# A change to a kernel

A Trainium2 kernel in Tile for eight cores. Each change is traced through the code before it is run; then its result is given, and at the end why.

## The inputs

From the reference program:

~~~python
kernel_name = 'mk_recurrent_d1_jaxref_r4_5c5fb3'
~~~

The reference program's inputs, by name, type and shape, before any split over the cores:

~~~text
L0_attn_x: bfloat16 [32, 512, 256]
L0_attn_x_proj_w: bfloat16 [64, 256]
L0_attn_dt_proj_w: bfloat16 [256, 32]
L0_attn_dt_proj_b: bfloat16 [256]
L0_attn_A_log: bfloat16 [256, 16]
L0_attn_D: bfloat16 [256]
L0_attn_x_proj_b_w: bfloat16 [64, 256]
L0_attn_dt_proj_b_w: bfloat16 [256, 32]
L0_attn_dt_proj_b_b: bfloat16 [256]
L0_attn_A_b_log: bfloat16 [256, 16]
L0_attn_D_b: bfloat16 [256]
L0_ffn_Wp1: bfloat16 [256, 128]
L0_ffn_bp1: bfloat16 [128]
L0_ffn_Wp2: bfloat16 [128, 8]
L0_ffn_bp2: bfloat16 [8]
L0_ffn_W1: bfloat16 [8, 256, 512]
L0_ffn_b1: bfloat16 [8, 512]
L0_ffn_W2: bfloat16 [8, 512, 256]
L0_ffn_b2: bfloat16 [8, 256]
L0_ffn_Wo: bfloat16 [256, 256]
L0_ffn_bo: bfloat16 [256]
~~~

## The kernel

This version passes the check below.

~~~python
import concourse.bass as bass
import concourse.tile as tile
from concourse import mybir
from concourse.kernels.custom_comms.mesh import tile_mesh_allgather_device
F32 = mybir.dt.float32
BF = mybir.dt.bfloat16
ACTF = mybir.ActivationFunctionType
ALU = mybir.AluOpType
ET = mybir.EngineType
NB, L, DI, NS, R = 4, 512, 256, 16, 32
P = "L0_attn_"
Q = "L0_ffn_"
LA = 12
CBN = 4
def input_shard_spec():
    return {"L0_attn_x": (("core_a", "core_b", "hbm"), None, None)}
def is_b(b, k, s):
    if b == 0 and k == 0 and s < 8:
        return False
    if b == 3 and k == 1 and s >= NS - 3:
        return False
    return s % 2 == 1
def kernel(tc, ins, outs):
    nc = tc.nc
    x_in, out = ins[P + "x"], outs[0]
    V, S, G, T, SY = nc.vector, nc.scalar, nc.gpsimd, nc.tensor, nc.sync
    from contextlib import ExitStack
    with ExitStack() as st:
        cst = st.enter_context(tc.sbuf_pool(name="cst", bufs=1))
        wk = st.enter_context(tc.sbuf_pool(name="wk", bufs=2))
        hp = st.enter_context(tc.sbuf_pool(name="hp", bufs=5))
        dgp = st.enter_context(tc.sbuf_pool(name="dgp", bufs=4))
        drp = st.enter_context(tc.tile_pool(name="drp", bufs=1, space=bass.MemoryType.DRAM))
        bxp = st.enter_context(tc.psum_pool(name="bxp", bufs=2))
        yp = st.enter_context(tc.psum_pool(name="yp", bufs=1))
        mp = st.enter_context(tc.psum_pool(name="mp", bufs=2))
        st.enter_context(tc.manual_schedule(engines={ET.PE, ET.Activation, ET.DVE, ET.Pool}))
        def ps(shape, dt=F32):
            return mp.tile(shape, dt, name="m", tag="m")
        xs = [cst.tile([128, 4, DI], BF, name="x%d" % b) for b in range(NB)]
        def ldx(b):
            SY.dma_start(out=xs[b][:], in_=x_in[b, :, :].rearrange("(j p) d -> p j d", p=128))
        xl = cst.tile([4, DI], BF, name="xl")
        pw = cst.tile([64, 2, DI], BF, name="pw")
        dtw = cst.tile([128, 2, 2, R], BF, name="dtw")
        al = cst.tile([128, 2, 2, NS], BF, name="al")
        dsm = cst.tile([128, 2, 2, 2], BF, name="dsm")
        wp1 = cst.tile([128, 2, 128], BF, name="wp1")
        wp2 = cst.tile([128, 8], BF, name="wp2")
        bp1 = cst.tile([128, 1], BF, name="bp1")
        bp2 = cst.tile([1, 8], BF, name="bp2")
        wo = cst.tile([128, 2, DI], BF, name="wo")
        bo = cst.tile([1, DI], BF, name="bo")
        ldx(0)
        S.dma_start(out=xl[:], in_=x_in[:, L - 1, :])
        names = (("dt_proj_w", "A_log", "D", "dt_proj_b"), ("dt_proj_b_w", "A_b_log", "D_b", "dt_proj_b_b"))
        S.dma_start(out=pw[:, 0, :], in_=ins[P + "x_proj_w"][:, :])
        SY.dma_start(out=dtw[:, :, 0, :], in_=ins[P + names[0][0]][:, :].rearrange("(h p) r -> p h r", p=128))
        S.dma_start(out=pw[:, 1, :], in_=ins[P + "x_proj_b_w"][:, :])
        SY.dma_start(out=dtw[:, :, 1, :], in_=ins[P + names[1][0]][:, :].rearrange("(h p) r -> p h r", p=128))
        S.dma_start(out=wp1[:], in_=ins[Q + "Wp1"][:, :].rearrange("(h p) d -> p h d", p=128))
        for k, (a, b_, c, d_) in enumerate(names):
            SY.dma_start(out=dsm[:, 1, k, :], in_=ins[P + d_][:].rearrange("(h p) -> p h", p=128))
        SY.dma_start(out=bp1[:], in_=ins[Q + "bp1"][:].unsqueeze(1))
        for k, (a, b_, c, d_) in enumerate(names):
            SY.dma_start(out=al[:, :, k, :], in_=ins[P + b_][:, :].rearrange("(h p) r -> p h r", p=128))
        SY.dma_start(out=wp2[:], in_=ins[Q + "Wp2"][:, :])
        SY.dma_start(out=bp2[:], in_=ins[Q + "bp2"][:].unsqueeze(0))
        for k, (a, b_, c, d_) in enumerate(names):
            SY.dma_start(out=dsm[:, 0, k, :], in_=ins[P + c][:].rearrange("(h p) -> p h", p=128))
        for b in range(1, NB):
            ldx(b)
        SY.dma_start(out=wo[:], in_=ins[Q + "Wo"][:, :].rearrange("(h p) d -> p h d", p=128))
        SY.dma_start(out=bo[:], in_=ins[Q + "bo"][:].unsqueeze(0))
        ones = cst.tile([128, 128], BF, name="ones")
        ident = cst.tile([128, 128], BF, name="ident")
        identf = cst.tile([128, 128], F32, name="identf")
        mhalf = cst.tile([128, 4], F32, name="mhalf")
        mvx = cst.tile([128, NB + 1, 4, 2], F32, name="mvx")
        rsx = cst.tile([128, NB + 1, 4], F32, name="rsx")
        pre = cst.tile([128, 1], F32, name="pre")
        V.memset(ones[:], 1.0)
        V.memset(mhalf[:], -0.5)
        V.memset(mvx[:], 1.0)
        S.activation(pre[:], mhalf[:, 0:1], ACTF.Gelu)
        G.affine_select(out=ident[:], in_=ones[:], pattern=[[1, 128]], compare_op=ALU.is_equal, fill=0.0, base=0, channel_multiplier=-1)
        G.tensor_copy(identf[:], ident[:])
        at = [cst.tile([128, 1025], BF, name="a%d" % i) for i in range(LA)]
        for t in at:
            G.memset(t[:, 0:1025:512], 0.0)
        def stats(b, js):
            bs = [wk.tile([128, 6], F32, name="bs", bufs=6) for _ in js]
            for q, j in zip(bs, js):
                V.bn_stats(q[:], xs[b][:, j, :])
            for q, j in zip(bs, js):
                V.bn_aggr(mvx[:, b, j, :], q[:])
        def rstd(b, n=4):
            v = wk.tile([128, 4], F32, name="ve")
            V.tensor_scalar(v[:, 0:n], mvx[:, b, 0:n, 1], 1e-5, None, ALU.add)
            G.tensor_tensor(rsx[:, b, 0:n], v[:, 0:n], mhalf[:, 0:n], ALU.pow)
        xn = {}
        def norm(b, j):
            if j == 0:
                xn[b] = wk.tile([128, 4, DI], BF, name="xn", tag="t2", bufs=3)
            V.tensor_scalar(xn[b][:, j, :], xs[b][:, j, :], mvx[:, b, j, 0:1], rsx[:, b, j:j + 1], ALU.subtract, ALU.mult)
        xnT = [cst.tile([128, 2, 512], BF, name="xnT%d" % b) for b in range(NB)]
        def tpose_pe(b):
            m = ps([128, 2, 4, 128], BF)
            for j in range(4):
                for h in range(2):
                    T.transpose(m[:, h, j, :], xn[b][:, j, h * 128:h * 128 + 128], ident[:])
            return m[:].rearrange("p h j t -> p h (j t)")
        Wd = [[cst.tile([128, 2, DI], BF, name="Wd%d%d" % (k, q)) for q in range(2)] for k in range(2)]
        pbT = cst.tile([128, 2, 64], BF, name="pbT")
        BC = [cst.tile([128, 4, 64], BF, name="BC%d" % b) for b in range(NB)]
        de = [[cst.tile([128, 2, 512], F32, name="de%d%d" % (b, k)) for k in range(2)] for b in range(NB)]
        uT = [[cst.tile([128, 4, DI], BF, name="uT%d%d" % (b, k)) for k in range(2)] for b in range(NB)]
        CTd = [drp.tile([32, 512], BF, name="CTd%d" % b) for b in range(NB)]
        dsf = cst.tile([128, 2, 2, 2], F32, name="dsf")
        gt = [cst.tile([128, 4, DI], BF, name="gt%d" % b) for b in range(NB)]
        def bc_pe(b):
            m = ps([128, 4, 64])
            for j in range(4):
                for h in range(2):
                    T.matmul(m[:, j, :], xnT[b][:, h, j * 128:j * 128 + 128], pbT[:, h, :], start=(h == 0), stop=(h == 1))
            return m
        def sp_pe(b, k, h):
            m = ps([128, 512])
            for q in range(2):
                for hi in range(2):
                    T.matmul(m[:], Wd[k][q][:, hi, h * 128:h * 128 + 128], xnT[b][:, hi, :], start=(q == 0 and hi == 0), stop=(q == 1 and hi == 1))
            return m
        def sp_act(m, b, k, h):
            S.activation(de[b][k][:, h, :], m[:], ACTF.Softplus, bias=dsf[:, 1, k, h:h + 1])
        def utr_pe(u):
            m = ps([128, 2, 4, 128], BF)
            for h in range(2):
                for j in range(4):
                    T.transpose(m[:, h, j, :], u[:, h, j * 128:j * 128 + 128], ident[:])
            return m
        def ut_out(b, k):
            return uT[b][k][:].rearrange("p j (h d) -> p h j d", h=2)
        def ct_pe(b):
            m = ps([32, 512])
            for h in range(2):
                T.matmul(m[:], pbT[:, h, 32:64], xnT[b][:, h, :], start=(h == 0), stop=(h == 1))
            return m
        def ct_act(m, b):
            ct = wk.tile([32, 512], BF, name="ct")
            S.activation(ct[:], m[:], ACTF.Copy)
            SY.dma_start(out=CTd[b][:], in_=ct[:])
        LR = NB
        bsl = wk.tile([128, 6], F32, name="bs", bufs=6)
        V.bn_stats(bsl[:4], xl[:])
        V.bn_aggr(mvx[:4, LR, 0, :], bsl[:4])
        rstd(LR, 1)
        stats(0, range(4))
        rstd(0)
        xln = cst.tile([4, DI], F32, name="xln")
        V.tensor_scalar(xln[:], xl[:], mvx[:4, LR, 0, 0:1], rsx[:4, LR, 0:1], ALU.subtract, ALU.mult)
        for q in range(10):
            m = ps([128, 128])
            for j in range(4):
                T.matmul(m[:], ones[:], ones[:], start=(j == 0), stop=(j == 3))
        m = ps([128, 2, 2, 32], BF)
        for h in range(2):
            for k in range(2):
                T.transpose(m[:, h, k, :], pw[32:64, k, h * 128:h * 128 + 128], ident[32:64, 32:64], tile_position=(32, 0))
        S.activation(pbT[:].rearrange("p h (q k s) -> p h k q s", q=2, k=2)[:, 0], m[:, 0].rearrange("p k (q s) -> p k q s", q=2), ACTF.Copy)
        S.activation(pbT[:].rearrange("p h (q k s) -> p h k q s", q=2, k=2)[:, 1], m[:, 1].rearrange("p k (q s) -> p k q s", q=2), ACTF.Copy)
        m = ps([32, 2, 2, 128], BF)
        for k in range(2):
            for h in range(2):
                T.transpose(m[:, k, h, :], dtw[:, h, k, :], ident[:])
        dtwT = cst.tile([32, 2, DI], BF, name="dtwT")
        S.activation(dtwT[:].rearrange("p k (h d) -> p k h d", h=2), m[:], ACTF.Copy)
        mw = []
        for k in range(2):
            m = ps([128, 2, DI])
            for hi in range(2):
                T.matmul(m[:, hi, :], pw[0:32, k, hi * 128:hi * 128 + 128], dtwT[:, k, :], start=True, stop=True)
            S.activation(Wd[k][0][:], m[:], ACTF.Copy)
            mw.append(m)
        G.tensor_copy(dsf[:, 1], dsm[:, 1])
        wp1f = cst.tile([128, 2, 128], F32, name="wp1f")
        G.tensor_copy(wp1f[:], wp1[:])
        bp1f = cst.tile([128, 1], F32, name="bp1f")
        G.tensor_copy(bp1f[:], bp1[:])
        V.tensor_tensor(Wd[0][1][:], mw[0][:], Wd[0][0][:], ALU.subtract)
        for j in range(4):
            norm(0, j)
        mt = tpose_pe(0)
        S.activation(xnT[0][:, 0, :], mt[:, 0, :], ACTF.Copy)
        V.tensor_copy(xnT[0][:, 1, :], mt[:, 1, :])
        V.tensor_tensor(Wd[1][1][:], mw[1][:], Wd[1][0][:], ALU.subtract)
        m = ps([128, 2, 4])
        for h in range(2):
            T.transpose(m[:, h, :], xln[:, h * 128:h * 128 + 128], identf[:4, :4])
        xlT = cst.tile([128, 2, 4], F32, name="xlT")
        V.tensor_copy(xlT[:], m[:])
        m = ps([128, 4])
        for h in range(2):
            T.matmul(m[:], wp1f[:, h, :], xlT[:, h, :], start=(h == 0), stop=(h == 1))
        gl = cst.tile([128, 4], F32, name="gl")
        S.activation(gl[:], m[:], ACTF.Gelu, bias=bp1f[:, 0:1])
        u = wk.tile([128, 2, 512], BF, name="u", tag="t2", bufs=3)
        sp_act(sp_pe(0, 0, 0), 0, 0, 0)
        V.tensor_tensor(u[:, 0], de[0][0][:, 0, :], xnT[0][:, 0, :], ALU.mult)
        sp_act(sp_pe(0, 0, 1), 0, 0, 1)
        V.tensor_tensor(u[:, 1], de[0][0][:, 1, :], xnT[0][:, 1, :], ALU.mult)
        mb = bc_pe(0)
        V.tensor_copy(BC[0][:], mb[:])
        mu = utr_pe(u)
        for h in range(2):
            V.tensor_copy(ut_out(0, 0)[:, h], mu[:, h])
        sp_act(sp_pe(0, 1, 0), 0, 1, 0)
        sp_act(sp_pe(0, 1, 1), 0, 1, 1)
        aneg = cst.tile([128, 2, 2, NS], F32, name="aneg")
        S.activation(aneg[:], al[:], ACTF.Exp)
        V.tensor_scalar(aneg[:], aneg[:], -1.0, None, ALU.mult)
        rt = {"W": {}}
        def consts():
            wp2f = cst.tile([128, 8], F32, name="wp2f")
            V.tensor_copy(wp2f[:], wp2[:])
            bp2f = cst.tile([1, 8], F32, name="bp2f")
            V.tensor_copy(bp2f[:], bp2[:])
            m = ps([1, 4, 8])
            for b in range(NB):
                T.matmul(m[:, b, :], gl[:, b:b + 1], wp2f[:], start=True, stop=True)
            V.tensor_copy(dsf[:, 0], dsm[:, 0])
            dsum = cst.tile([128, 2], F32, name="dsum")
            V.tensor_tensor(dsum[:], dsf[:, 0, 0, :], dsf[:, 0, 1, :], ALU.add)
            diagd = cst.tile([128, 2, 128], BF, name="diagd")
            for h in range(2):
                V.tensor_scalar(diagd[:, h, :], ident[:], dsum[:, h:h + 1], None, ALU.mult)
            rt["diagd"] = diagd
            yield
            lg = cst.tile([1, 4, 8], F32, name="lg")
            V.tensor_tensor(lg[:], m[:], bp2f[:].unsqueeze(1).to_broadcast([1, 4, 8]), ALU.add)
            mx = cst.tile([1, 4, 8], F32, name="mx")
            ix = cst.tile([1, 4, 8], mybir.dt.uint32, name="ix")
            for b in range(NB):
                V.max_with_indices(mx[:, b, :], ix[:, b, :], lg[:, b, :])
            rt["ix"] = ix
            bos = cst.tile([1, DI], BF, name="bos")
            V.tensor_scalar(bos[:], bo[:], 0.3, None, ALU.mult)
            rt["bos"] = bos
            yield
        def wload(b):
            e = nc.sync.value_load(rt["ix"][0:1, b, 0:1], min_val=0, max_val=7)
            w1 = wk.tile([128, 2, 512], BF, name="w1", bufs=3)
            w2 = wk.tile([128, 4, DI], BF, name="w2", bufs=3)
            b1 = cst.tile([128, 4], BF, name="b1_%d" % b)
            b2 = cst.tile([128, 2], BF, name="b2_%d" % b)
            SY.dma_start(out=w1[:], in_=ins[Q + "W1"][bass.ds(e, 1), :, :].rearrange("e (h p) f -> p (e h) f", p=128))
            SY.dma_start(out=w2[:], in_=ins[Q + "W2"][bass.ds(e, 1), :, :].rearrange("e (h p) f -> p (e h) f", p=128))
            SY.dma_start(out=b1[:], in_=ins[Q + "b1"][bass.ds(e, 1), :].rearrange("e (h p) -> p (e h)", p=128))
            SY.dma_start(out=b2[:], in_=ins[Q + "b2"][bass.ds(e, 1), :].rearrange("e (h p) -> p (e h)", p=128))
            b1f = cst.tile([128, 4], F32, name="b1f_%d" % b)
            b2f = cst.tile([128, 2], F32, name="b2f_%d" % b)
            rt["W"][b] = (w1, w2, b1f, b2f, b1, b2)
        hold = [False]
        state_done = set()
        def pipe(items):
            prev = None
            for pe, post in items:
                if prev:
                    prev[1](prev[0])
                prev = (pe(), post)
                yield
            prev[1](prev[0])
        def ut_items(b, k):
            u = wk.tile([128, 2, 512], BF, name="u", tag="t2", bufs=3)
            G.tensor_tensor(u[:], de[b][k][:], xnT[b][:], ALU.mult)
            return (lambda: utr_pe(u), lambda m: S.activation(ut_out(b, k), m[:], ACTF.Copy))
        def late_u(b, k):
            it = ut_items(b, k)
            yield
            yield
            yield from pipe([it])
        def background():
            yield from consts()
            u01 = ut_items(0, 1)
            for b in range(3):
                wload(b)
            yield from pipe([(lambda: ct_pe(0), lambda m: ct_act(m, 0))])
            yield
            yield from pipe([u01])
            for b in range(1, NB):
                stats(b, (0, 1))
                yield
                stats(b, (2, 3))
                yield
                rstd(b)
                yield
                if b > 1:
                    yield from tpc(b - 1)
                norm(b, 0)
                norm(b, 1)
                yield
                norm(b, 2)
                norm(b, 3)
                yield
            yield from tpc(NB - 1)
            hold[0] = True
            its = []
            for b in range(1, NB):
                for k in range(2):
                    for h in range(2):
                        its.append((lambda b=b, k=k, h=h: sp_pe(b, k, h), lambda m, b=b, k=k, h=h: sp_act(m, b, k, h)))
            yield from pipe(its)
            hold[0] = False
            state_done.add("de")
            yield
            yield from late_u(1, 0)
            for b in range(NB):
                yield from ffn(b)
                if b < NB - 1:
                    yield from late_u(b + 1, 1)
                if b < NB - 2:
                    yield from late_u(b + 2, 0)
        def tpc(b):
            def post(m):
                S.activation(xnT[b][:], m, ACTF.Copy)
            def bcpost(m):
                S.activation(BC[b][:], m[:], ACTF.Copy)
            yield from pipe([(lambda: tpose_pe(b), post)])
            yield from pipe([(lambda: bc_pe(b), bcpost), (lambda: ct_pe(b), lambda m: ct_act(m, b))])
        def ffn(b):
            if b == 1:
                wload(3)
            w1, w2, b1f, b2f, b1, b2 = rt["W"][b]
            G.tensor_copy(b1f[:], b1[:])
            G.tensor_scalar(b2f[:], b2[:], 0.3, 1.0, ALU.mult, ALU.mult)
            yield
            h1 = wk.tile([128, 4, 512], BF, name="h1", bufs=1)
            rr = wk.tile([128, 2, 512], BF, name="rr")
            def up(f):
                m = ps([128, 512])
                for h in range(2):
                    T.matmul(m[:], w1[:, h, f * 128:f * 128 + 128], xnT[b][:, h, :], start=(h == 0), stop=(h == 1))
                return m
            def down(q):
                m = ps([128, 512])
                for f in range(4):
                    T.matmul(m[:], w2[:, f, q * 128:q * 128 + 128], h1[:, f, :], start=(f == 0), stop=(f == 3))
                return m
            def gate_pe(i):
                m = ps([128, 2, DI])
                for jj in range(2):
                    j = i * 2 + jj
                    for q in range(2):
                        T.matmul(m[:, jj, :], rr[:, q, j * 128:j * 128 + 128], wo[:, q, :], start=(jj == 0 and q == 0), stop=False)
                    T.matmul(m[:, jj, :], ones[0:1, :], rt["bos"][:], start=False, stop=False)
                    for h in range(2):
                        T.matmul(m[:, jj, h * 128:h * 128 + 128], xnT[b][:, h, j * 128:j * 128 + 128], ident[:], start=False, stop=(jj == 1 and h == 1))
                return m
            tz = {}
            def gate_act(m, i):
                mm = m[:].rearrange("p a d -> p (a d)")
                th = wk.tile([128, 512], BF, name="th", tag="t1", bufs=6)
                zb = wk.tile([128, 512], BF, name="zb", tag="t1", bufs=6)
                S.activation(th[:], mm, ACTF.Tanh, scale=0.5)
                S.activation(zb[:], mm, ACTF.Copy)
                tz[i] = (th, zb)
            def gate_pool(i):
                th, zb = tz[i]
                go = gt[b][:, i * 2:i * 2 + 2, :].rearrange("p a d -> p (a d)")
                G.tensor_tensor(th[:], th[:], zb[:], ALU.mult)
                G.tensor_tensor(go, th[:], zb[:], ALU.add)
            hold[0] = True
            yield from pipe([(lambda f=f: up(f), lambda m, f=f: S.activation(h1[:, f, :], m[:], ACTF.Gelu, bias=b1f[:, f:f + 1])) for f in range(4)])
            hold[0] = False
            yield
            yield from pipe([(lambda q=q: down(q), lambda m, q=q: S.activation(rr[:, q, :], m[:], ACTF.Identity, scale=0.3, bias=b2f[:, q:q + 1])) for q in range(2)])
            yield
            yield from pipe([(lambda i=i: gate_pe(i), lambda m, i=i: gate_act(m, i)) for i in range(2)])
            yield
            gate_pool(0)
            yield
            yield
            gate_pool(1)
            yield
            state_done.add(b)
        units = [(b, k, s) for b in range(NB) for k in range(2) for s in range(NS)]
        n = len(units)
        bx_t, h_t, hT_t, pr_t, dgB, dgC, cbt, ys = {}, {}, {}, {}, {}, {}, {}, {}
        ep = [0]
        def exp():
            i = ep[0]
            b, k, s = units[i]
            o = 0 if k else 1
            for h in range(2):
                S.activation(at[i % LA][:, h * 512 + 1:h * 512 + 512], de[b][k][:, h, o:o + 511], ACTF.Exp, scale=aneg[:, h, k, s:s + 1])
            ep[0] += 1
        def pump(i, most):
            c = 0
            while ep[0] < n and ep[0] <= i + 1:
                exp()
                c += 1
            if hold[0]:
                return
            while ep[0] < n and ep[0] < i + LA and c < most and (ep[0] < 32 or "de" in state_done):
                exp()
                c += 1
        def diag(b, c, nm):
            d = dgp.tile([128, 4, 128], BF, name=nm)
            G.affine_select(out=d[:], in_=BC[b][:, :, c:c + 1].to_broadcast([128, 4, 128]), pattern=[[0, 4], [1, 128]], compare_op=ALU.is_equal, fill=0.0, base=0, channel_multiplier=-1)
            return d
        def mkB(i):
            if i < n:
                b, k, s = units[i]
                dgB[i] = diag(b, k * 16 + s, "dgB")
        def mkC(i):
            if i < n and not is_b(*units[i]):
                b, k, s = units[i]
                dgC[i] = diag(b, 32 + k * 16 + s, "dgC")
        def loadC(i):
            if i >= n or not is_b(*units[i]):
                return
            b, k, s = units[i]
            q = s // (2 * CBN)
            if (b, k, q) not in cbt:
                t = dgp.tile([128, CBN, 512], BF, name="cb", bufs=2)
                r0 = k * 16 + q * 2 * CBN
                src = CTd[b][r0 + 1:r0 + 2 * CBN:2, :]
                SY.dma_start(out=t[:], in_=src.unsqueeze(0).to_broadcast([128, CBN, 512]))
                cbt[b, k, q] = t
        def bx(i):
            if i >= n:
                return
            b, k, s = units[i]
            m = bxp.tile([128, 2, 512], F32, name="bx")
            bx_t[i] = m
            for h in range(2):
                for j in range(4):
                    T.matmul(m[:, h, j * 128:j * 128 + 128], uT[b][k][:, j, h * 128:h * 128 + 128], dgB[i][:, j, :], start=True, stop=True)
        def scan(i):
            b, k, s = units[i]
            h_t[i] = hp.tile([128, 1024], BF, name="h")
            x = bx_t[i][:].rearrange("p h t -> p (h t)")
            if k:
                V.tensor_tensor_scan(h_t[i][:][:, ::-1], at[i % LA][:, 1:1025][:, ::-1], x[:, ::-1], 0.0, ALU.mult, ALU.add)
            else:
                V.tensor_tensor_scan(h_t[i][:], at[i % LA][:, 0:1024], x, 0.0, ALU.mult, ALU.add)
        def tr(i):
            if is_b(*units[i]):
                return
            hT_t[i] = ps([128, 8, 128], BF)
            for j in range(8):
                T.transpose(hT_t[i][:, j, :], h_t[i][:, j * 128:j * 128 + 128], ident[:])
        def post(i):
            b, k, s = units[i]
            if is_b(b, k, s):
                p = hp.tile([128, 2, 512], BF, name="pr", bufs=3)
                c = cbt[b, k, s // (2 * CBN)][:, (s % (2 * CBN)) // 2, :]
                G.tensor_tensor(p[:], h_t[i][:].rearrange("p (h t) -> p h t", h=2), c.unsqueeze(1).to_broadcast([128, 2, 512]), ALU.mult)
                pr_t[i] = p
            else:
                t = hp.tile([128, 2, 4, 128], BF, name="hT", bufs=3)
                S.activation(t[:].rearrange("p h j d -> p (h j) d"), hT_t[i][:], ACTF.Copy)
                hT_t[i] = t
        def yinit(b):
            for q in range(2):
                ys[b, q] = yp.tile([128, 2, DI], F32, name="y%d" % q)
                for jj in range(2):
                    for h in range(2):
                        t0 = (q * 2 + jj) * 128
                        T.matmul(ys[b, q][:, jj, h * 128:h * 128 + 128], xnT[b][:, h, t0:t0 + 128], rt["diagd"][:, h, :], start=(jj == 0 and h == 0), stop=False)
        left = {b: n // NB for b in range(NB)}
        def cm(i):
            b, k, s = units[i]
            if left[b] == n // NB:
                yinit(b)
            left[b] -= 1
            for j in range(4):
                y = ys[b, j // 2][:, j % 2, :]
                stop = (left[b] == 0 and j % 2 == 1)
                if is_b(b, k, s):
                    for h in range(2):
                        T.matmul(y[:, h * 128:h * 128 + 128], pr_t[i][:, h, j * 128:j * 128 + 128], ident[:], start=False, stop=stop and h == 1)
                else:
                    T.matmul(y.rearrange("p (h d) -> p h d", h=2), dgC[i][:, j, :], hT_t[i][:, :, j, :], start=False, stop=stop)
        def final(b, q, eng):
            tmp = wk.tile([128, 512], F32, name="tmp")
            V.scalar_tensor_tensor(tmp[:], ys[b, q][:].rearrange("p a d -> p (a d)"), 0.5, gt[b][:, q * 2:q * 2 + 2, :].rearrange("p a d -> p (a d)"), ALU.mult, ALU.mult)
            og = wk.tile([128, 512], BF, name="og", tag="t1", bufs=6)
            eng.tensor_tensor(og[:], tmp[:], xs[b][:, q * 2:q * 2 + 2, :].rearrange("p a d -> p (a d)"), ALU.add)
            return og
        def gather(b, q, og):
            ev = wk.tile([128, 8, 512], BF, name="ev")
            tile_mesh_allgather_device(tc, ev[:], og[:], "R p f -> S p R f", replica_groups=[list(range(8))])
            for hf in range(2):
                SY.dma_start(out=out[:, :, :].rearrange("(r q) (j p) d -> q j p r d", q=4, p=128)[b, q * 2 + hf], in_=ev[:, :, hf * 256:hf * 256 + 256])
        exp()
        exp()
        for i in range(4):
            mkB(i)
        mkC(0)
        bx(0)
        bx(1)
        bg = background()
        post_ops = {}
        fin = {}
        pend = []
        for i in range(n):
            for f in post_ops.pop(i, []):
                f()
            mkB(i + 4)
            mkC(i + 1)
            loadC(i + 5)
            next(bg, None)
            if is_b(*units[i]) or 0 not in state_done:
                next(bg, None)
            pump(i, 2)
            scan(i)
            tr(i)
            bx(i + 2)
            pend.append((i + (3 if is_b(*units[i]) else 2), i))
            for e in [e for e in pend if e[0] <= i]:
                cm(e[1])
                pend.remove(e)
            post(i)
            b = units[i][0]
            if i % 32 == 31 and b < NB - 1:
                for q in range(2):
                    post_ops.setdefault(i + 4, []).append(lambda b=b, q=q: fin.__setitem__((b, q), final(b, q, G)))
                    post_ops.setdefault(i + 7 + 4 * q, []).append(lambda b=b, q=q: gather(b, q, fin[b, q]))
        for e in pend:
            cm(e[1])
        for _ in bg:
            raise AssertionError("background work left")
        b = NB - 1
        for q in range(2):
            gather(b, q, final(b, q, V))
~~~

## The check

Each version is built for the chip and then run in the instruction-level simulator with its race detector on. The run must end, and the outputs must be finite and agree with the reference within bounds. A version can fail by a data race, a semaphore race, a deadlock, NaN or inf, wrong values, a read of memory that it has not written, or a refusal by the build. The simulator fills memory that was never written with NaN and refuses most reads of bytes that still belong to an earlier tile. Tile gives a tile its slot at its first write; tiles of one tag take their slots in the order in which the code first writes them, while other ready work may be reordered; a deadlock over slots is found when the kernel is built.

## Change 1, to the kernel above

~~~diff
--- before.py
+++ after.py
@@ -10,16 +10,15 @@
 NB, L, DI, NS, R = 4, 512, 256, 16, 32
 P = "L0_attn_"
 Q = "L0_ffn_"
-LA = 12
-CBN = 4
+LA = 11
 def input_shard_spec():
     return {"L0_attn_x": (("core_a", "core_b", "hbm"), None, None)}
 def is_b(b, k, s):
-    if b == 0 and k == 0 and s < 8:
+    if b == 0 and k == 0 and s < 9:
         return False
-    if b == 3 and k == 1 and s >= NS - 3:
+    if b == NB - 1 and k == 1 and s >= NS - 3:
         return False
-    return s % 2 == 1
+    return s % 3 != 0
 def kernel(tc, ins, outs):
     nc = tc.nc
     x_in, out = ins[P + "x"], outs[0]
@@ -59,11 +58,11 @@
         S.dma_start(out=pw[:, 1, :], in_=ins[P + "x_proj_b_w"][:, :])
         SY.dma_start(out=dtw[:, :, 1, :], in_=ins[P + names[1][0]][:, :].rearrange("(h p) r -> p h r", p=128))
         S.dma_start(out=wp1[:], in_=ins[Q + "Wp1"][:, :].rearrange("(h p) d -> p h d", p=128))
-        for k, (a, b_, c, d_) in enumerate(names):
-            SY.dma_start(out=dsm[:, 1, k, :], in_=ins[P + d_][:].rearrange("(h p) -> p h", p=128))
         SY.dma_start(out=bp1[:], in_=ins[Q + "bp1"][:].unsqueeze(1))
         for k, (a, b_, c, d_) in enumerate(names):
             SY.dma_start(out=al[:, :, k, :], in_=ins[P + b_][:, :].rearrange("(h p) r -> p h r", p=128))
+        for k, (a, b_, c, d_) in enumerate(names):
+            SY.dma_start(out=dsm[:, 1, k, :], in_=ins[P + d_][:].rearrange("(h p) -> p h", p=128))
         SY.dma_start(out=wp2[:], in_=ins[Q + "Wp2"][:, :])
         SY.dma_start(out=bp2[:], in_=ins[Q + "bp2"][:].unsqueeze(0))
         for k, (a, b_, c, d_) in enumerate(names):
@@ -72,6 +71,12 @@
             ldx(b)
         SY.dma_start(out=wo[:], in_=ins[Q + "Wo"][:, :].rearrange("(h p) d -> p h d", p=128))
         SY.dma_start(out=bo[:], in_=ins[Q + "bo"][:].unsqueeze(0))
+        zt = wk.tile([128, 4, 512], BF, name="h1", bufs=1)
+        G.memset(zt[:], 0.0)
+        img = [drp.tile([16, 65536], BF, name="img%d" % k) for k in range(2)]
+        for k in (1, 0):
+            for q in range(4):
+                SY.dma_start(out=img[k][q * 4:q * 4 + 4, :].rearrange("c (p f) -> p c f", p=128), in_=zt[:])
         ones = cst.tile([128, 128], BF, name="ones")
         ident = cst.tile([128, 128], BF, name="ident")
         identf = cst.tile([128, 128], F32, name="identf")
@@ -82,7 +87,7 @@
         V.memset(ones[:], 1.0)
         V.memset(mhalf[:], -0.5)
         V.memset(mvx[:], 1.0)
-        S.activation(pre[:], mhalf[:, 0:1], ACTF.Gelu)
+        S.activation(pre[:], mhalf[:, 0:1], ACTF.Exp)
         G.affine_select(out=ident[:], in_=ones[:], pattern=[[1, 128]], compare_op=ALU.is_equal, fill=0.0, base=0, channel_multiplier=-1)
         G.tensor_copy(identf[:], ident[:])
         at = [cst.tile([128, 1025], BF, name="a%d" % i) for i in range(LA)]
@@ -149,6 +154,10 @@
             ct = wk.tile([32, 512], BF, name="ct")
             S.activation(ct[:], m[:], ACTF.Copy)
             SY.dma_start(out=CTd[b][:], in_=ct[:])
+        def warm(n):
+            m = ps([128, 128])
+            for j in range(n):
+                T.matmul(m[:], ones[:], ones[:], start=(j == 0), stop=(j == n - 1))
         LR = NB
         bsl = wk.tile([128, 6], F32, name="bs", bufs=6)
         V.bn_stats(bsl[:4], xl[:])
@@ -158,22 +167,23 @@
         rstd(0)
         xln = cst.tile([4, DI], F32, name="xln")
         V.tensor_scalar(xln[:], xl[:], mvx[:4, LR, 0, 0:1], rsx[:4, LR, 0:1], ALU.subtract, ALU.mult)
-        for q in range(10):
-            m = ps([128, 128])
-            for j in range(4):
-                T.matmul(m[:], ones[:], ones[:], start=(j == 0), stop=(j == 3))
+        warm(30)
         m = ps([128, 2, 2, 32], BF)
         for h in range(2):
             for k in range(2):
                 T.transpose(m[:, h, k, :], pw[32:64, k, h * 128:h * 128 + 128], ident[32:64, 32:64], tile_position=(32, 0))
-        S.activation(pbT[:].rearrange("p h (q k s) -> p h k q s", q=2, k=2)[:, 0], m[:, 0].rearrange("p k (q s) -> p k q s", q=2), ACTF.Copy)
-        S.activation(pbT[:].rearrange("p h (q k s) -> p h k q s", q=2, k=2)[:, 1], m[:, 1].rearrange("p k (q s) -> p k q s", q=2), ACTF.Copy)
+        for h in range(2):
+            S.activation(pbT[:].rearrange("p h (q k s) -> p h k q s", q=2, k=2)[:, h], m[:, h].rearrange("p k (q s) -> p k q s", q=2), ACTF.Copy)
         m = ps([32, 2, 2, 128], BF)
         for k in range(2):
             for h in range(2):
                 T.transpose(m[:, k, h, :], dtw[:, h, k, :], ident[:])
         dtwT = cst.tile([32, 2, DI], BF, name="dtwT")
         S.activation(dtwT[:].rearrange("p k (h d) -> p k h d", h=2), m[:], ACTF.Copy)
+        wp1f = cst.tile([128, 2, 128], F32, name="wp1f")
+        S.activation(wp1f[:], wp1[:], ACTF.Copy)
+        bp1f = cst.tile([128, 1], F32, name="bp1f")
+        S.activation(bp1f[:], bp1[:], ACTF.Copy)
         mw = []
         for k in range(2):
             m = ps([128, 2, DI])
@@ -181,17 +191,13 @@
                 T.matmul(m[:, hi, :], pw[0:32, k, hi * 128:hi * 128 + 128], dtwT[:, k, :], start=True, stop=True)
             S.activation(Wd[k][0][:], m[:], ACTF.Copy)
             mw.append(m)
+        aneg = cst.tile([128, 2, 2, NS], F32, name="aneg")
+        S.activation(aneg[:], al[:], ACTF.Exp)
         G.tensor_copy(dsf[:, 1], dsm[:, 1])
-        wp1f = cst.tile([128, 2, 128], F32, name="wp1f")
-        G.tensor_copy(wp1f[:], wp1[:])
-        bp1f = cst.tile([128, 1], F32, name="bp1f")
-        G.tensor_copy(bp1f[:], bp1[:])
-        V.tensor_tensor(Wd[0][1][:], mw[0][:], Wd[0][0][:], ALU.subtract)
+        G.tensor_scalar(aneg[:], aneg[:], -1.0, 1.0, ALU.mult, ALU.mult)
         for j in range(4):
             norm(0, j)
-        mt = tpose_pe(0)
-        S.activation(xnT[0][:, 0, :], mt[:, 0, :], ACTF.Copy)
-        V.tensor_copy(xnT[0][:, 1, :], mt[:, 1, :])
+        V.tensor_tensor(Wd[0][1][:], mw[0][:], Wd[0][0][:], ALU.subtract)
         V.tensor_tensor(Wd[1][1][:], mw[1][:], Wd[1][0][:], ALU.subtract)
         m = ps([128, 2, 4])
         for h in range(2):
@@ -203,21 +209,22 @@
             T.matmul(m[:], wp1f[:, h, :], xlT[:, h, :], start=(h == 0), stop=(h == 1))
         gl = cst.tile([128, 4], F32, name="gl")
         S.activation(gl[:], m[:], ACTF.Gelu, bias=bp1f[:, 0:1])
+        warm(8)
+        mt = tpose_pe(0)
+        S.activation(xnT[0][:, 0, :], mt[:, 0, :], ACTF.Copy)
+        V.tensor_copy(xnT[0][:, 1, :], mt[:, 1, :])
         u = wk.tile([128, 2, 512], BF, name="u", tag="t2", bufs=3)
         sp_act(sp_pe(0, 0, 0), 0, 0, 0)
         V.tensor_tensor(u[:, 0], de[0][0][:, 0, :], xnT[0][:, 0, :], ALU.mult)
+        mb = bc_pe(0)
+        V.tensor_copy(BC[0][:], mb[:])
         sp_act(sp_pe(0, 0, 1), 0, 0, 1)
         V.tensor_tensor(u[:, 1], de[0][0][:, 1, :], xnT[0][:, 1, :], ALU.mult)
-        mb = bc_pe(0)
-        V.tensor_copy(BC[0][:], mb[:])
+        sp_act(sp_pe(0, 1, 0), 0, 1, 0)
         mu = utr_pe(u)
         for h in range(2):
             V.tensor_copy(ut_out(0, 0)[:, h], mu[:, h])
-        sp_act(sp_pe(0, 1, 0), 0, 1, 0)
         sp_act(sp_pe(0, 1, 1), 0, 1, 1)
-        aneg = cst.tile([128, 2, 2, NS], F32, name="aneg")
-        S.activation(aneg[:], al[:], ACTF.Exp)
-        V.tensor_scalar(aneg[:], aneg[:], -1.0, None, ALU.mult)
         rt = {"W": {}}
         def consts():
             wp2f = cst.tile([128, 8], F32, name="wp2f")
@@ -248,8 +255,8 @@
             yield
         def wload(b):
             e = nc.sync.value_load(rt["ix"][0:1, b, 0:1], min_val=0, max_val=7)
-            w1 = wk.tile([128, 2, 512], BF, name="w1", bufs=3)
-            w2 = wk.tile([128, 4, DI], BF, name="w2", bufs=3)
+            w1 = wk.tile([128, 2, 512], BF, name="w1")
+            w2 = wk.tile([128, 4, DI], BF, name="w2")
             b1 = cst.tile([128, 4], BF, name="b1_%d" % b)
             b2 = cst.tile([128, 2], BF, name="b2_%d" % b)
             SY.dma_start(out=w1[:], in_=ins[Q + "W1"][bass.ds(e, 1), :, :].rearrange("e (h p) f -> p (e h) f", p=128))
@@ -260,7 +267,8 @@
             b2f = cst.tile([128, 2], F32, name="b2f_%d" % b)
             rt["W"][b] = (w1, w2, b1f, b2f, b1, b2)
         hold = [False]
-        state_done = set()
+        ready = {("de", 0)}
+        ffn_up = {}
         def pipe(items):
             prev = None
             for pe, post in items:
@@ -278,47 +286,45 @@
             yield
             yield
             yield from pipe([it])
+        def prep(b):
+            stats(b, (0, 1))
+            yield
+            stats(b, (2, 3))
+            yield
+            rstd(b)
+            yield
+            yield
+            for j in range(0, 4, 2):
+                norm(b, j)
+                norm(b, j + 1)
+                yield
+            yield from tpc(b)
+            ready.add(("BC", b))
+        def sp_items(b):
+            return [(lambda k=k, h=h: sp_pe(b, k, h), lambda m, k=k, h=h: sp_act(m, b, k, h)) for k in range(2) for h in range(2)]
         def background():
             yield from consts()
-            u01 = ut_items(0, 1)
-            for b in range(3):
-                wload(b)
+            wload(0)
             yield from pipe([(lambda: ct_pe(0), lambda m: ct_act(m, 0))])
-            yield
-            yield from pipe([u01])
-            for b in range(1, NB):
-                stats(b, (0, 1))
+            ready.add(("BC", 0))
+            yield from late_u(0, 1)
+            for b in range(NB):
+                if b < NB - 1:
+                    wload(b + 1)
+                    yield from prep(b + 1)
+                f = ffn(b)
+                f.send(None)
+                hold[0] = True
+                its = sp_items(b + 1) if b < NB - 1 else []
+                yield from pipe(its + ffn_up[b])
+                hold[0] = False
+                ready.add(("de", b + 1))
                 yield
-                stats(b, (2, 3))
-                yield
-                rstd(b)
-                yield
-                if b > 1:
-                    yield from tpc(b - 1)
-                norm(b, 0)
-                norm(b, 1)
-                yield
-                norm(b, 2)
-                norm(b, 3)
-                yield
-            yield from tpc(NB - 1)
-            hold[0] = True
-            its = []
-            for b in range(1, NB):
-                for k in range(2):
-                    for h in range(2):
-                        its.append((lambda b=b, k=k, h=h: sp_pe(b, k, h), lambda m, b=b, k=k, h=h: sp_act(m, b, k, h)))
-            yield from pipe(its)
-            hold[0] = False
-            state_done.add("de")
-            yield
-            yield from late_u(1, 0)
-            for b in range(NB):
-                yield from ffn(b)
+                if b < NB - 1:
+                    yield from late_u(b + 1, 0)
+                yield from f
                 if b < NB - 1:
                     yield from late_u(b + 1, 1)
-                if b < NB - 2:
-                    yield from late_u(b + 2, 0)
         def tpc(b):
             def post(m):
                 S.activation(xnT[b][:], m, ACTF.Copy)
@@ -327,12 +333,9 @@
             yield from pipe([(lambda: tpose_pe(b), post)])
             yield from pipe([(lambda: bc_pe(b), bcpost), (lambda: ct_pe(b), lambda m: ct_act(m, b))])
         def ffn(b):
-            if b == 1:
-                wload(3)
             w1, w2, b1f, b2f, b1, b2 = rt["W"][b]
             G.tensor_copy(b1f[:], b1[:])
             G.tensor_scalar(b2f[:], b2[:], 0.3, 1.0, ALU.mult, ALU.mult)
-            yield
             h1 = wk.tile([128, 4, 512], BF, name="h1", bufs=1)
             rr = wk.tile([128, 2, 512], BF, name="rr")
             def up(f):
@@ -359,29 +362,23 @@
             def gate_act(m, i):
                 mm = m[:].rearrange("p a d -> p (a d)")
                 th = wk.tile([128, 512], BF, name="th", tag="t1", bufs=6)
-                zb = wk.tile([128, 512], BF, name="zb", tag="t1", bufs=6)
                 S.activation(th[:], mm, ACTF.Tanh, scale=0.5)
-                S.activation(zb[:], mm, ACTF.Copy)
-                tz[i] = (th, zb)
-            def gate_pool(i):
-                th, zb = tz[i]
+                tz[i] = (th, mm)
+            def gate_mul(i):
+                th, mm = tz[i]
                 go = gt[b][:, i * 2:i * 2 + 2, :].rearrange("p a d -> p (a d)")
-                G.tensor_tensor(th[:], th[:], zb[:], ALU.mult)
-                G.tensor_tensor(go, th[:], zb[:], ALU.add)
-            hold[0] = True
-            yield from pipe([(lambda f=f: up(f), lambda m, f=f: S.activation(h1[:, f, :], m[:], ACTF.Gelu, bias=b1f[:, f:f + 1])) for f in range(4)])
-            hold[0] = False
+                V.scalar_tensor_tensor(go, th[:], 1.0, mm, ALU.add, ALU.mult)
+            ffn_up[b] = [(lambda f=f: up(f), lambda m, f=f: S.activation(h1[:, f, :], m[:], ACTF.Gelu, bias=b1f[:, f:f + 1])) for f in range(4)]
             yield
             yield from pipe([(lambda q=q: down(q), lambda m, q=q: S.activation(rr[:, q, :], m[:], ACTF.Identity, scale=0.3, bias=b2f[:, q:q + 1])) for q in range(2)])
             yield
-            yield from pipe([(lambda i=i: gate_pe(i), lambda m, i=i: gate_act(m, i)) for i in range(2)])
-            yield
-            gate_pool(0)
-            yield
-            yield
-            gate_pool(1)
-            yield
-            state_done.add(b)
+            for i in range(2):
+                m = gate_pe(i)
+                yield
+                gate_act(m, i)
+                yield
+                gate_mul(i)
+            ready.add(("gt", b))
         units = [(b, k, s) for b in range(NB) for k in range(2) for s in range(NS)]
         n = len(units)
         bx_t, h_t, hT_t, pr_t, dgB, dgC, cbt, ys = {}, {}, {}, {}, {}, {}, {}, {}
@@ -393,38 +390,46 @@
             for h in range(2):
                 S.activation(at[i % LA][:, h * 512 + 1:h * 512 + 512], de[b][k][:, h, o:o + 511], ACTF.Exp, scale=aneg[:, h, k, s:s + 1])
             ep[0] += 1
-        def pump(i, most):
-            c = 0
-            while ep[0] < n and ep[0] <= i + 1:
+        debt = [0.0]
+        def pump(i):
+            while ep[0] < n and ep[0] < i + LA and ("de", units[ep[0]][0]) in ready:
+                if ep[0] > i + 2 and (hold[0] or debt[0] + 1.22 > 2.4):
+                    break
                 exp()
-                c += 1
-            if hold[0]:
+                debt[0] += 1.22
+        def diag(b, c, d):
+            G.affine_select(out=d, in_=BC[b][:, :, c:c + 1].to_broadcast([128, 4, 128]), pattern=[[0, 4], [1, 128]], compare_op=ALU.is_equal, fill=0.0, base=0, channel_multiplier=-1)
+        def scatter(b, k):
+            assert ("BC", b) in ready
+            for j in range(4):
+                t = img[k][:]
+                dst = bass.AP(tensor=t.tensor, offset=t.offset + j * 128, ap=[[513, 128], [65536, 16]])
+                SY.dma_start(out=dst, in_=BC[b][:, j, k * 16:k * 16 + 16])
+        def mkB(i):
+            if i >= n or i in dgB:
                 return
-            while ep[0] < n and ep[0] < i + LA and c < most and (ep[0] < 32 or "de" in state_done):
-                exp()
-                c += 1
-        def diag(b, c, nm):
-            d = dgp.tile([128, 4, 128], BF, name=nm)
-            G.affine_select(out=d[:], in_=BC[b][:, :, c:c + 1].to_broadcast([128, 4, 128]), pattern=[[0, 4], [1, 128]], compare_op=ALU.is_equal, fill=0.0, base=0, channel_multiplier=-1)
-            return d
-        def mkB(i):
-            if i < n:
-                b, k, s = units[i]
-                dgB[i] = diag(b, k * 16 + s, "dgB")
+            b, k, s = units[i]
+            d = dgp.tile([128, 2, 4, 128], BF, name="dgB", bufs=6)
+            if b == 0 and k == 0:
+                for q in range(2):
+                    diag(b, k * 16 + s + q, d[:, q])
+            else:
+                SY.dma_start(out=d[:].rearrange("p q j t -> p q (j t)"), in_=img[k][s:s + 2, :].rearrange("q (p f) -> p q f", p=128))
+            dgB[i], dgB[i + 1] = d[:, 0], d[:, 1]
         def mkC(i):
             if i < n and not is_b(*units[i]):
                 b, k, s = units[i]
-                dgC[i] = diag(b, 32 + k * 16 + s, "dgC")
+                dgC[i] = dgp.tile([128, 4, 128], BF, name="dgC", bufs=4)
+                diag(b, 32 + k * 16 + s, dgC[i][:])
         def loadC(i):
             if i >= n or not is_b(*units[i]):
                 return
             b, k, s = units[i]
-            q = s // (2 * CBN)
+            q = s // 3
             if (b, k, q) not in cbt:
-                t = dgp.tile([128, CBN, 512], BF, name="cb", bufs=2)
-                r0 = k * 16 + q * 2 * CBN
-                src = CTd[b][r0 + 1:r0 + 2 * CBN:2, :]
-                SY.dma_start(out=t[:], in_=src.unsqueeze(0).to_broadcast([128, CBN, 512]))
+                t = dgp.tile([128, 2, 512], BF, name="cb", bufs=4)
+                r0 = k * 16 + 3 * q + 1
+                SY.dma_start(out=t[:], in_=CTd[b][r0:r0 + 2, :].unsqueeze(0).to_broadcast([128, 2, 512]))
                 cbt[b, k, q] = t
         def bx(i):
             if i >= n:
@@ -453,7 +458,7 @@
             b, k, s = units[i]
             if is_b(b, k, s):
                 p = hp.tile([128, 2, 512], BF, name="pr", bufs=3)
-                c = cbt[b, k, s // (2 * CBN)][:, (s % (2 * CBN)) // 2, :]
+                c = cbt[b, k, s // 3][:, s % 3 - 1, :]
                 G.tensor_tensor(p[:], h_t[i][:].rearrange("p (h t) -> p h t", h=2), c.unsqueeze(1).to_broadcast([128, 2, 512]), ALU.mult)
                 pr_t[i] = p
             else:
@@ -487,14 +492,15 @@
             og = wk.tile([128, 512], BF, name="og", tag="t1", bufs=6)
             eng.tensor_tensor(og[:], tmp[:], xs[b][:, q * 2:q * 2 + 2, :].rearrange("p a d -> p (a d)"), ALU.add)
             return og
+        evs = {}
         def gather(b, q, og):
             ev = wk.tile([128, 8, 512], BF, name="ev")
             tile_mesh_allgather_device(tc, ev[:], og[:], "R p f -> S p R f", replica_groups=[list(range(8))])
+            evs[b, q] = ev
+        def store(b, q):
             for hf in range(2):
-                SY.dma_start(out=out[:, :, :].rearrange("(r q) (j p) d -> q j p r d", q=4, p=128)[b, q * 2 + hf], in_=ev[:, :, hf * 256:hf * 256 + 256])
-        exp()
-        exp()
-        for i in range(4):
+                SY.dma_start(out=out[:, :, :].rearrange("(r q) (j p) d -> q j p r d", q=4, p=128)[b, q * 2 + hf], in_=evs[b, q][:, :, hf * 256:hf * 256 + 256])
+        for i in range(0, 4, 2):
             mkB(i)
         mkC(0)
         bx(0)
@@ -503,29 +509,41 @@
         post_ops = {}
         fin = {}
         pend = []
+        pump(0)
+        def at_step(i, f):
+            post_ops.setdefault(i, []).append(f)
+        at_step(6, lambda: scatter(0, 1))
+        for b in range(1, NB):
+            at_step(32 * b - 12, lambda b=b: scatter(b, 0))
+            at_step(32 * b + 2, lambda b=b: scatter(b, 1))
         for i in range(n):
+            debt[0] = max(0.0, debt[0] - 2.18)
             for f in post_ops.pop(i, []):
                 f()
-            mkB(i + 4)
+            for j in range(i // 2 * 2, i + (5 if i < 12 else 9), 2):
+                mkB(j)
             mkC(i + 1)
-            loadC(i + 5)
-            next(bg, None)
-            if is_b(*units[i]) or 0 not in state_done:
-                next(bg, None)
-            pump(i, 2)
+            loadC(i + 6)
+            pump(i)
             scan(i)
+            bx(i + 2)
             tr(i)
-            bx(i + 2)
             pend.append((i + (3 if is_b(*units[i]) else 2), i))
             for e in [e for e in pend if e[0] <= i]:
                 cm(e[1])
                 pend.remove(e)
             post(i)
+            if not is_b(*units[i]):
+                debt[0] += 0.9
+            for q in range(0 if i < 1 else 2 if i < 4 or hold[0] or is_b(*units[i]) else 1):
+                if next(bg, 0) is None:
+                    debt[0] += 0.45
             b = units[i][0]
             if i % 32 == 31 and b < NB - 1:
                 for q in range(2):
-                    post_ops.setdefault(i + 4, []).append(lambda b=b, q=q: fin.__setitem__((b, q), final(b, q, G)))
-                    post_ops.setdefault(i + 7 + 4 * q, []).append(lambda b=b, q=q: gather(b, q, fin[b, q]))
+                    at_step(i + 4, lambda b=b, q=q: fin.__setitem__((b, q), final(b, q, G)))
+                    at_step(i + 7 + 6 * q, lambda b=b, q=q: gather(b, q, fin[b, q]))
+                    at_step(i + 12 + 6 * q, lambda b=b, q=q: store(b, q))
         for e in pend:
             cm(e[1])
         for _ in bg:
@@ -533,3 +551,4 @@
         b = NB - 1
         for q in range(2):
             gather(b, q, final(b, q, V))
+            store(b, q)
~~~

### Trace

1. Hunks in order.
- `LA` 12 to 11; `CBN` removed; `is_b` becomes `s % 3 != 0`.
- The `dsm` bias loads move later on the sync queue.
- New `zt` under tag `h1`; new DRAM tiles `img[0..1]`, zeroed by eight DMAs.
- `pre` uses Exp; `warm` replaces a loop; `wp1f`, `bp1f`, `aneg` move between engines; the prologue is reordered.
- `w1`/`w2` go from three buffers to two. `background`, `prep`, `ffn` and `ready` are rewritten.
- The gate drops `zb` and reads PSUM tile `m` (tag `m`) on VectorE.
- `pump` budgets by `debt`. `dgB` becomes a pair tile with 6 slots, loaded from `img` after `scatter`.
- `cb` becomes [128,2,512] with 4 slots. `bx` precedes `tr`. `store` is split from `gather`.

2. `is_b` and `cb`. With q = s // 3, rows are `k*16 + 3*q + 1` and the next. For s=1,2: rows 1,2, index `s % 3 - 1` = 0,1. For s=14: q=4, rows 13,14. Unit s=15 is not b. The maximum row is 30 of 32. At b=0,k=0, s=9 is divisible by 3, so the first b unit is 10. `loadC(i + 6)` takes the slot of a tile four groups back, whose products have been issued. Indices and slots agree.

3. `at`. `ep < i + LA` allows at most unit i+10, with slot (i+10)%11 = (i-1)%11, whose scan is already issued. Does every scan have its exponentials? The loop breaks only for `ep[0] > i + 2`, so units through i+2 exist whenever "de" is ready. `pump(0)` before the loop issues units 0, 1 and 2.

4. Background by hand. i=0 takes no step; i=1 takes both yields of `consts`, so `diagd` exists before `cm(0)` at i=2. At i=2 `ct_pe(0)`, then its post, then ("BC",0) is added. i=3 finishes two steps of `late_u(0,1)`. i=4..9 take `u` post plus stats, stats, rstd, an empty step, norm, norm. i=10 and 11 (two steps each) run `tpc(1)`, add ("BC",1) and begin the eight-item pipe, which ends around i=16. `uT[0][1]` is complete at i=4, needed at i=14. An iteration has 9+8+1+3+7+3 = 31 yields against about 52 steps per batch, so later batches run ahead: BC 2 near i=33 against `scatter(2,0)` at 52. Total yields are about 111, well below the available steps, so the final assertion does not fire.

5. `img` addresses. Row c is viewed as (p f) with f = 512. Diagonal element p of block j is at 512p + 128j + p, which is `j * 128` plus step 513. The largest is 127·513 + 384 = 65535, the last element of a row. The channel step is 65536 over 16 rows. The hand-built pattern is in DRAM, so the partition rule for SBUF operands does not touch it. The zero DMAs cover 4 rows × 4 per `k`, all 16 rows. The source `BC[b][:, j, k*16:k*16+16]` is [128,16], matching. The loaded [128,2,512] matches the pair tile.

6. `img` timing. `scatter(0,1)` at 6; the first read of `img[1]` is `mkB(16)` at i=12. Batch b: `scatter(b,0)` at 32b-12, first read at 32b-8; `scatter(b,1)` at 32b+2, first read at 32b+8. The previous batch's last `img[1]` read, pair 32b-2, is issued by 32b-10; the previous `img[0]` reads are far earlier. Code order is right each way. What enforces it? The Trainium skill's DMA page says two DMAs on one queue are not ordered and only a full completion semaphore orders them. Here Tile derives such waits from the accesses, and the custom pattern keeps `tensor=t.tensor` and `t.offset`, so it names the same tile. The four `j` scatters touch disjoint elements of it. Whether the tracking follows a hand-built pattern exactly is not printed; nothing printed detaches it.

7. `dgB` slots. At i=12 pairs 16, 18, 20 are created; they replace pairs 4, 6, 8, all consumed by `bx` through unit 13. For b=0,k=0 both halves come from `affine_select`; lookahead before i=12 stops at pair 14, so no early read of `img[1]`. `dgC`: `mkC(i+1)` reuses the slot of i-3, whose `cm` was issued at i-1, even in the run of non-b units 0..9.

8. Gate. `V.scalar_tensor_tensor(go, th[:], 1.0, mm, ALU.add, ALU.mult)` gives (tanh+1)·z, equal to the old sum. It has one PSUM input, as allowed, and SBUF output. Does holding `m` until `gate_mul` close a cycle with two slots? The worst case is `gate_pe` at the second call of s=14, `gate_act` at s=15, `gate_mul` at the following s=0. Two `tr` tiles are allocated between. The second may make TensorE wait, but `gate_mul` depends only on `gate_pe` and `gate_act`, both ahead of that wait; the DVE scan before it needs `bx` already issued. No cycle.

9. y banks. `cm(30)` and `cm(31)` are at 33, `cm(32)` with `yinit(1)` at 34, `final(0)` at 35. TensorE waits for `final`; DVE work in step 34 is `scan(34)` (bx issued at 32) and at most two background calls. A gate needs three calls from `gate_pe` to `gate_mul`, so no step-34 DVE instruction depends on a matmul behind `yinit`. gt[0] completes near i=23. The wait resolves. No batch's `cm` crosses another's.

10. `zt` and `h1` share one slot; `h1` is first written after the zero DMAs have read it. `mw[0]` and `mw[1]` hold both `m` slots until the two subtractions, which need no later PE result (norms are SBUF only). `aneg` is fully written by ACT, then Pool, before `pump(0)`. `debt` and `evs` are defined before use. `ev`: each store precedes reuse two gathers later.

11. Space, per partition, padded to 32 bytes. cst: loads and small tiles 13632; `at` 11·2080 = 22880; xnT 8192; Wd 4096; pbT 256; BC 2048; de 32768; uT 16384; dsf 32; gt 8192; prologue 3424; consts 1504; expert biases 512: 113920. wk: bs, ve 256; t2 6144; ct 2048; w1, w2 8192; h1 4096; rr 4096; t1 6144; tmp 4096; ev 16384: 51456. hp 22528. dgp 12288 + 4096 + 8192 = 24576. Sum 212480 against about 208 KiB, a few hundred bytes spare. The earlier version sums to 210464. It fits, unless the gather helper, whose body is left out, takes more than that. PSUM stays 2 + 4 + 2 = 8 banks.

12. Weighing. No certain fault was found. The riskiest new access is the strided `scatter` into `img`, closed by the handle in `bass.AP(tensor=t.tensor, ...)` and by the step numbers of step 6. Lesser risks are the margin of a few hundred bytes and a race over the hand-built pattern. The forecast is a pass.

Verdict before the run: it passes the check (chance of passing: 77 in 100).

### Result

The version passed the check.

## Why change 1 passed

A near version produced NaN or inf:

~~~text
concourse.bass_interp.WorkerFailure: Worker process crashed during simulation: 1 (exit code 1), 2 (exit code 1), 3 (exit code 1), 4 (exit code 1), 5 (exit code 1), 6 (exit code 1), 7 (exit code 1), 8 (exit code 1)
Worker 1 raised bass_rust.NonfiniteError: CTd0_231 has 131072 nan elements, 100%
(The other workers' errors are in this exception's `raised`, and on stderr.)
~~~

From that version to this one:

~~~diff
--- before.py
+++ after.py
@@ -15,5 +15,5 @@
     return {"L0_attn_x": (("core_a", "core_b", "hbm"), None, None)}
 def is_b(b, k, s):
-    if b == 0 and k == 0 and s < 6:
+    if b == 0 and k == 0 and s < 9:
         return False
     if b == NB - 1 and k == 1 and s >= NS - 3:
@@ -536,5 +536,5 @@
             if not is_b(*units[i]):
                 debt[0] += 0.9
-            for q in range(0 if i < 1 else 2 if hold[0] or is_b(*units[i]) else 1):
+            for q in range(0 if i < 1 else 2 if i < 4 or hold[0] or is_b(*units[i]) else 1):
                 if next(bg, 0) is None:
                     debt[0] += 0.45
~~~

The place most easily broken is the first read of `CTd[0]`. The build follows the order in which the code writes accesses, so a `loadC` placed ahead of `ct_act` reads DRAM nobody has filled.

With `s < 9`, and 9 divisible by 3, the first b unit is 10, so `loadC(i + 6)` first reads `CTd[0]` at i=4. The `2 if i < 4` count runs two background calls at each of i=1, 2 and 3. The two `consts` yields go at i=1, `ct_pe(0)` and `ct_act(m, 0)` at i=2. The write precedes the read by two steps.

In the near version `s < 6` makes unit 7 the first b unit, loaded at i=1. With one call per step, `ct_act` runs only at the end of i=4. The message fits: `CTd0_231 has 131072 nan elements, 100%` equals 128·2·512, the broadcast read of that `cb` tile; the tile itself has 16384 elements.

By count, either edit alone would still fail (not run): with two calls the write falls at i=2, after the load at i=1; with `s < 9` alone the load at i=4 precedes the background call of the same step. The NaN fill is the check's rule; the order comes from the code.

On a chip. No chip run of this version is shown, and a pass in the simulator leaves that open.

The trace in hindsight. The forecast was right. Step 4 decides it, placing `ct_pe(0)` and its post at i=2; but step 2 checked rows and slots of `cb` and named the first b unit, and no step set the first `loadC` at i=4 against that write. Step 12 named `scatter` as the riskiest access instead.

One number is false: step 4's "BC 2 near i=33". After the yield at i=15 come 13 yields and 9 of `prep`, so the 23rd call adds it, at i=29, still ahead of 52.

The space sum of 212480 recounts. The pass settles, for the simulator, step 6's doubt over the hand-built pattern and step 11's over the helper; both rested on code left out.

To carry over. When a generator's steps write a DRAM tile that a lookahead load reads, count generator calls up to the write and compare with the step of the first load, including the order within a step; moving the first consumer or the call count shifts either side.
